# A change to a kernel

A Trainium2 kernel in raw Bass. Each change is traced through the code before it is run; then its result is given, and at the end why.

## The inputs

From the reference program:

~~~python
kernel_name = 'mk_gnn_resnorm_d1_gnn_r8_4d3c3c'
~~~

The reference program's inputs, by name, type and shape:

~~~text
x: float32 [6250, 256]
src: int32 [206250]
dst: int32 [206250]
L0_gnn_W_gc: float32 [256, 256]
L0_gnn_b_gc: float32 [256]
L0_gnn_W_res: float32 [256, 256]
L0_gnn_b_res: float32 [256]
L0_gnn_Wg: float32 [256, 64]
L0_gnn_bg: float32 [64]
L0_gnn_w1: float32 [64, 256, 512]
L0_gnn_b1: float32 [64, 512]
L0_gnn_w2: float32 [64, 512, 256]
L0_gnn_b2: float32 [64, 256]
L0_gnn_gamma: float32 [256]
L0_gnn_beta: float32 [256]
~~~

## The kernel

This version passes the check below. Parts that the changes do not touch are left out, as marked.

~~~python
from contextlib import ExitStack
import concourse.bass as bass
from concourse import mybir
ALU = mybir.AluOpType
ACT = mybir.ActivationFunctionType
AX = mybir.AxisListType
F32 = mybir.dt.float32
F32R = mybir.dt.float32r
BF16 = mybir.dt.bfloat16
I32 = mybir.dt.int32
U32 = mybir.dt.uint32
ds = bass.ds
P = 128
# ... lines 14 to 17 left out
HC = 16
ROW = 256
WN = 2
WB = 8
OHB = 4
NOWHERE = 1 << 20
SC = 8
def gnn_kernel(nc, x, src, dst, W_gc, b_gc, W_res, b_res, Wg, bg, w1, b1, w2, b2, gamma, beta, out):
    N, D = x.shape
    E = src.shape[0]
# ... lines 28 to 30 left out
    NB = -(-N // P)
    NPAD = NB * P
    TAIL = N - (NB - 1) * P
    EC = E // P
    EREST = E - EC * P
    NHG = -(-(EC + 1) // HC)
    LEAD = 5
    NROW = -(-E // ROW)
    PADROWS = -(-(NROW * ROW + P) // (P * SC)) * (P * SC) // ROW
    EPAD = PADROWS * ROW
    NSG = EPAD // (P * SC)
    NWT = -(-(NB * P // WN) // P)
    WPB = P // WN
    BPB = WPB // WB
    WV = WN * NB
    LROWS = CAP + P
    NSLOT = NEXP * LROWS
    TMAX = (2 * N + NEXP * (P - 1)) // P + 1
# ... lines 49 to 54 left out
    NPC = NB // BLK7
    assert NB % BLK7 == 0 and (NB - 1) % (2 * BPG) == 0 and NPAIR * 2 + 1 == NB and NPAIR % 2 == 0
    assert NHG % 2 == 1 and NROW % 2 == 0 and BPB == 2 * OHB and NB % 2 == 1 and NHG // 2 - LEAD < NB and WV * 4 <= 512
# ... lines 58 to 66 left out
    with ExitStack() as ctx:
        def sb(name, shape, dt=F32):
            return ctx.enter_context(nc.sbuf_tensor(name, shape, dt))
        def sem(name):
            return ctx.enter_context(nc.semaphore(name))
        with nc.sbuf_tensor("parts_r", [P, NB * 2 * D], F32R) as parts_r:
            parts = parts_r[:, :].rearrange("p (b d) -> p b d", b=NB)
        big = sb("big", [P, NB * 2 * D])
        G = big[:, :].rearrange("p (b d) -> p b d", b=NB)
        F = big[:, 0:NB * D].rearrange("p (b d) -> p b d", b=NB)
        FB = NB * D
        ybuf = big[:, FB:FB + 2 * BPG * 2 * D].rearrange("p (s b k d) -> p s b k d", s=2, b=BPG, k=2)
# ... lines 79 to 85 stand in the diff
        def part(at, words):
            return work[:, at:at + words]
        OH1, OH2 = WB * P // 2, WB * WV // 2
        oh_lo = [part(AW + s * OH1, OH1).bitcast(BF16).rearrange("p (v w) -> p v w", w=WB) for s in range(OHB)]
        oh_v = [part(AW + OHB * OH1 + s * OH2, OH2).bitcast(BF16).rearrange("p (v w) -> p v w", w=WB) for s in range(OHB)]
# ... lines 91 to 97 stand in the diff
        iota_hi16 = part(2 * EW + HB1, HB2).bitcast(BF16).rearrange("p (v c) -> p v c", c=HC)
        A1 = 2 * EW + HB1 + HB2
        bases_i = work[0:1, A1:A1 + NROW].bitcast(I32)
        bases_f = work[0:1, A1:A1 + NROW]
        spare = part(A1 + NROW, NROW // 2).bitcast(BF16)
        pick = part(A1, 4 * P).rearrange("p (m n) -> p m n", m=4)
        A2 = AW - NWT * ROW
        found = part(A2, NWT * ROW).bitcast(I32).rearrange("p (t c) -> p t c", t=NWT)
        dst_w = part(A2, NWT * P).bitcast(I32).rearrange("p (t c) -> p t c", t=NWT)
        src_w = part(A2 + NWT * P, NWT * P).bitcast(I32).rearrange("p (t c) -> p t c", t=NWT)
        rel_w = part(A2, NWT * P).rearrange("p (t c) -> p t c", t=NWT)
        low_w = part(A2 + NWT * P, NWT * P).rearrange("p (t c) -> p t c", t=NWT)
        hi_w = part(0, NWT * P).bitcast(I32).rearrange("p (t c) -> p t c", t=NWT)
        padlist = part(A2, NSLOT // P * 4).bitcast(I32).rearrange("p (r c) -> p r c", c=4)
# ... lines 112 to 118 stand in the diff
        slow_hot = part(AW + SC * D, SC * P).rearrange("p (c n) -> p c n", c=SC)
        assert SC * (D + P) <= OHW and 2 * BLK7 <= NB
        w1s = part(0, RING * K * H).rearrange("p (s k h) -> p s k h", s=RING, k=K)
        w2s = big[:, FB:FB + RING * HK * D].rearrange("p (s k d) -> p s k d", s=RING, k=HK)
        b2s = big[:, FB + RING * HK * D:FB + RING * (HK + 1) * D].rearrange("p (s d) -> p s d", s=RING)
        T0 = RING * K * H
        xg = part(T0, RING * D).rearrange("p (s d) -> p s d", s=RING)
        T1 = T0 + RING * D
        xT = part(T1, 2 * D).rearrange("p (s k n) -> p s k n", s=2, k=K)
        T2 = T1 + 2 * D
        h1 = part(T2, 2 * H).rearrange("p (s k n) -> p s k n", s=2, k=HK)
        T3 = T2 + 2 * H
        hs = part(T3, 2 * H).rearrange("p (s h) -> p s h", s=2)
        T4 = T3 + 2 * H
        yo = part(T4, RING * D).rearrange("p (s d) -> p s d", s=RING)
        T5 = T4 + RING * D
        b1_s = work[0:NEXP, T5:T5 + H]
        assert T5 + H <= AW + OHW and T5 >= AW and FB + RING * (HK + 1) * D <= NB * 2 * D
        NWIN = NWT * P
# ... lines 138 to 145 stand in the diff
        iota_lo = sb("iota_lo", [P, P, WB], BF16)
        iota_v = sb("iota_v", [P, WV, WB], BF16)
        iota_i = sb("iota_i", [P, 128], I32)
        pcol_i = sb("pcol_i", [P, 1], I32)
        win_i = sb("win_i", [P, NWT], I32)
        iota = sb("iota", [P, 192])
        pcol = sb("pcol", [P, 1])
        pcols = sb("pcols", [P, 4])
        ident = sb("ident", [P, P])
        onesf = sb("onesf", [P, P])
        zeros = sb("zeros", [P, D])
# ... lines 157 to 159 left out
        first_w = sb("first_w", [P, NWT])
        below = sb("below", [P, 3, NWT])
        signs = sb("signs", [P, 5, NWT])
        row_w = sb("row_w", [P, NWT], I32)
        edge_w = sb("edge_w", [P, NWT], I32)
        deg_w = sb("deg_w", [P, WN, NWT])
        held = sb("held", [P, 1])
        general_f = sb("general_f", [1, 1])
        general = sb("general", [1, 1], I32)
# ... lines 169 to 172 left out
        degs = sb("degs", [P, 2, NB])
        rs_out = sb("rs_out", [P, NB])
        rs_in = sb("rs_in", [P, 2 * NWT])
# ... lines 176 to 191 left out
        both = sb("both", [P, 2, 2, NEXP], BF16)
        before = sb("before", [P, 2, NEXP], BF16)
# ... lines 194 to 212 left out
        banks = ctx.enter_context(nc.psum_tensor("banks", [P, 8, 512], F32))
        bank = [banks[:, i, :] for i in range(8)]
        hist_ps = bank[0][:, 0:NB]
        prod_ps = [bank[1], bank[2]]
        fT_ps = bank[3][:, 0:K * P].rearrange("p (k n) -> p k n", k=K)
        bases_ps = banks[:, 4:6, 0:NROW // 2]
        small = bank[4]
        turned_ps = [bank[6 + m].rearrange("p (t n) -> p t n", t=4) for m in range(2)]
# ... lines 221 to 234 left out
        hist_ready, hist_used, hist_done = sem("hist_ready"), sem("hist_used"), sem("hist_done")
        deg_clipped, deg_root, rs_ready = sem("deg_clipped"), sem("deg_root"), sem("rs_ready")
        f_staged, fT_summed, fT_ready = sem("f_staged"), sem("fT_summed"), sem("fT_ready")
        bias_ready, multiplied, prod_copied = sem("bias_ready"), sem("multiplied"), sem("prod_copied")
        res_out = [sem(f"res_out{j}") for j in range(NPC)]
# ... lines 240 to 243 left out
        digits_ready, digits_turned, edges_ready = sem("digits_ready"), sem("digits_turned"), sem("edges_ready")
        deg_ready, deg_placed, general_ready, blocks_ready = sem("deg_ready"), sem("deg_placed"), sem("general_ready"), sem("blocks_ready")
# ... lines 246 to 271 left out
        block = ctx.enter_context(nc.Block())
        def x_out_total(parity):
            return 16 * sum(j % 2 == parity for j in range(NPAIR + 1))
        def list_out_total(parity):
            return sum(2 * (2 if j < NPAIR else 1) for j in range(NPAIR + 1) if j % 2 == parity)
        def blocks(a, b0, n):
            return a[b0 * P:(b0 + n) * P, :].rearrange("(b p) d -> p b d", p=P)
        def blocks_of(j):
            return 1 if isinstance(j, int) and j == NPAIR else 2
        def rows_of(j):
            return TAIL if isinstance(j, int) and j == NPAIR else P
# ... lines 283 to 290 stand in the diff
            sp.dma_start(bases_i[:, 0:NROW - 1], dst[0:(NROW - 1) * ROW].rearrange("(r c) -> r c", c=ROW)[:, 0:1].rearrange("r c -> c r"),
                         allow_slow_non_contiguous=True).then_inc(bases_in, 16)
            sp.dma_start(bases_i[:, NROW - 1:NROW], dst[(NROW - 1) * ROW:(NROW - 1) * ROW + 1].rearrange("(p c) -> p c", p=1)).then_inc(bases_in, 16)
            sp.wait_ge(tails_set, 1)
            sp.dma_start(src_i[0:EREST, EC:EC + 1], src[EC * P:E].rearrange("(p c) -> p c", c=1)).then_inc(src_in, 16)
            for m, (a, flat) in enumerate(((dst, dst_flat), (src, src_flat))):
                sp.dma_start(flat[0:EC * P].rearrange("(p c) -> p c", p=P), a[0:EC * P].rearrange("(p c) -> p c", p=P)).then_inc(pads_out, 16)
                sp.dma_start(flat[EC * P:E].rearrange("(p c) -> p c", p=1), a[EC * P:E].rearrange("(p c) -> p c", p=1)).then_inc(pads_out, 16)
                sp.dma_start(flat[E:EPAD].rearrange("(p c) -> p c", p=1), padends[:, m, :]).then_inc(pads_out, 16)
            sp.dma_start(G[:, 0:2 * BLK7, D:2 * D], blocks(x, 0, 2 * BLK7)).then_inc(feats_in, 16)
# ... lines 301 to 304 left out
            for j in range(NPC):
                sp.wait_ge(prod_copied, (j + 1) * BLK7 + 2)
                sp.dma_start(blocks(restab, j * BLK7, BLK7), G[:, j * BLK7:(j + 1) * BLK7, D:2 * D]).then_inc(res_out[j], 16)
            for j in range(NPC):
# ... lines 309 to 314 left out
            sp.wait_ge(general_ready, 1)
            is_general = sp.value_load(general[0:1, 0:1], min_val=0, max_val=1)
            with sp.If(is_general > 0):
                for j in range(NPC):
                    sp.wait_ge(piece_ready, j + 1)
                    sp.dma_start(blocks(htab, j * BLK7, BLK7), piece[j % 2]).then_inc(piece_out[j % 2], 16)
                with sp.Fori(0, NSG) as g:
# ... lines 322 to 324 left out
                with sp.Fori(0, NB) as b:
# ... lines 326 to 329 left out
                    sp.wait_ge(general_ready, 1)
# ... lines 331 to 336 left out
            sp.wait_ge(prod_copied, NB + 2)
            for s in range(2):
                load_res(s, s, 2)
            with sp.Fori(0, NPAIR // 2 - 1) as i:
# ... lines 341 to 353 left out
            last = sp.value_load(last_i[0:1, 0:1], min_val=1, max_val=TMAX)
            with sp.Fori(0, TLOOP // RING) as i:
                for s in range(RING):
                    t = i * RING + s
                    with sp.If(t < last + 1):
                        code = sp.value_load(tile_i[0:1, 0, ds(t, 1)], min_val=0, max_val=(8 * NEXP * RING) - 1)
# ... lines 360 to 367 left out
                        with sp.If(j == 0):
# ... lines 369 to 374 left out
                        with sp.Else():
                            sp.sem_inc(w_in[s], 48)
            n_tiles = sp.snap(last)
# ... lines 378 to 382 left out
            with sp.Fori(0, NFG // 2) as i:
# ... lines 384 to 407 left out
        def _(pool):
            pool.iota(iota_i[:, :], [[1, 128]], base=0, channel_multiplier=0)
            pool.iota(win_i[:, :], [[WN * P, NWT]], base=0, channel_multiplier=WN)
# ... lines 411 to 416 left out
            for t in range(NWT):
                pool.indirect_dma_start(found[:, t, :], None, dstpad, bass.IndirectOffsetOnAxis(ap=row_w[:, t:t + 1], axis=0)).then_inc(found_in, 16)
            pool.wait_ge(edge_ready, 1)
            for ends, flat, done in ((dst_w, dst_flat, dst_w_in), (src_w, src_flat, src_w_in)):
                for t in range(NWT):
                    pool.indirect_dma_start(ends[:, t, :], None, flat.rearrange("(n o) -> n o", o=1),
                                            bass.IndirectOffsetOnAxis(ap=edge_w[:, t:t + 1], axis=0)).then_inc(done, 16)
            pool.wait_ge(general_ready, 1)
            is_general = pool.value_load(general[0:1, 0:1], min_val=0, max_val=1)
            with pool.If(is_general > 0):
                for s in range(2):
                    pool.wait_ge(piece_out[s], 16 * sum(j % 2 == s for j in range(NPC)))
                with pool.Fori(0, NSG) as g:
                    loaded = pool.to_reg(g * 32 + 32)
                    pool.wait_ge(general_ready, 1)
# ... lines 432 to 447 left out
            with pool.Fori(0, NPAIR // 2) as i:
# ... lines 449 to 454 left out
            last = pool.value_load(last_i[0:1, 0:1], min_val=1, max_val=TMAX)
            def fetch(t, i, s):
                with pool.If(t < last + 1):
# ... lines 458 to 465 left out
            with pool.Fori(0, TLOOP // RING) as i:
                for s in range(RING):
                    t = i * RING + s
                    with pool.If(t < last):
# ... lines 470 to 482 left out
        def _(act):
            for m, w in enumerate((W_gc, W_res)):
# ... lines 485 to 491 left out
            nc.scalar.preload_act_table(ACT.Sign)
            def stage_feats(b):
                if not isinstance(b, int) or b > 0:
                    act.wait_ge(fT_summed, b)
                nc.scalar.copy(fblk, G[:, ds(b, 1), D:2 * D].rearrange("p b d -> p (b d)")).then_inc(f_staged, 1)
            def turn_feats(b, s):
                act.wait_ge(fT_summed, b + 1)
                nc.scalar.copy(fT[s], fT_ps).then_inc(fT_ready, 1)
            def copy_product(b, s):
                act.wait_ge(multiplied, b + 1)
                nc.scalar.copy(G[:, ds(b, 1), :].rearrange("p b d -> p (b d)"), prod_ps[s]).then_inc(prod_copied, 1)
            def feats_step(b, s):
                if not isinstance(b, int) or b > 0:
                    copy_product(b - 1, 1 - s)
                if not isinstance(b, int) or b + 1 < NB:
                    turn_feats(b + 1, 1 - s)
                if not isinstance(b, int) or b + 2 < NB:
                    stage_feats(b + 2)
            def share(b, first, n):
                return range((b - first) * NWT // n, (b - first + 1) * NWT // n)
            act.wait_ge(bases_ready, 1)
            for t in range(NWT):
                at = (spare[:, 0:NROW].rearrange("p (h r) -> p h r", h=2), banks[:, 1:3, 0:NROW // 2], banks[:, 6:8, 0:NROW // 2])[t % 3]
# ... lines 515 to 522 left out
            for b in range(2):
                feats_step(b, b)
            with act.Fori(1, B_FOUND[0] // 2) as i:
                for s in range(2):
                    feats_step(i * 2 + s, s)
            act.wait_ge(found_in, 16 * NWT)
            first, n = B_FOUND
            for b in range(first, first + n):
                feats_step(b, b % 2)
                for t in share(b, first, n):
                    count_below(found[:, t, :], found[:, t, :], below[:, 0, t:t + 1], signs[:, 1, t:t + 1])
            act.drain().then_inc(found_counted, 1)
            with act.Fori((first + n) // 2, B_WINDOW[0] // 2) as i:
                for s in range(2):
                    feats_step(i * 2 + s, s)
            act.wait_ge(dst_w_in, 16 * NWT)
            def count_window(t):
                tile = dst_w[:, ds(t, 1), :].rearrange("p t c -> p (t c)")
                act.drain()
                for m in range(3):
                    count_below(spare[:, m * P:(m + 1) * P], tile, below[:, m, ds(t, 1)], signs[:, 2 + m, ds(t, 1)])
            first, n = B_WINDOW
            for b in range(first, first + n):
                feats_step(b, b % 2)
# ... lines 547 to 581 stand in the diff
                act.wait_ge(general_ready, 1)
                act.wait_ge(built, n * BPB + (i + OHB + 1))
                nc.scalar.copy(counts[h][:, :, i * WB * WN:(i + 1) * WB * WN].rearrange("p b (h w) -> p h w b", h=2),
                               built_ps[i % 2][:, :, 0:WB * WV // 2].rearrange("p h (w b) -> p h w b", b=NB)).then_inc(evacuated, 1)
            def turn_x(j, nb):
                act.wait_ge(x_turned, j + 1)
                nc.scalar.copy(xTp[:, 0:nb], xT_ps[:, 0:nb]).then_inc(xT_ready, 1)
            def gate_exp(j, s, nb):
                act.wait_ge(gap_ready, j + 1)
                nc.scalar.activation(egap[:, s, 0:nb], gap[:, s, 0:nb], ACT.Exp).then_inc(egap_ready, 1)
            def step(j, s):
                before_it = not isinstance(j, int) or j > 0
                for h in range(2):
                    for i in range(BPB):
                        evacuate(j * 2 + (h + 1), 1 - h, i)
                        if (h, i) == (0, 1) and before_it:
# ... lines 598 to 607 stand in the diff
                for s in range(2):
                    step(i * 2 + s, s)
            turn_x(NPAIR - 1, 2)
            gate_exp(NPAIR - 1, (NPAIR - 1) % 2, 2)
            turn_x(NPAIR, 1)
            gate_exp(NPAIR, NPAIR % 2, 1)
            act.dma_start(b1_s, b1).then_inc(b1_in, 16)
            act.wait_ge(b1_turned, 1)
            nc.scalar.copy(b1T[:, :, :], bank[7][:, 0:HK * NEXP].rearrange("p (k e) -> p k e", k=HK)).then_inc(b1_ready, 1)
            act.wait_ge(tiles_ready, 1)
            act.drain()
            last = act.value_load(last_i[0:1, 0:1], min_val=1, max_val=TMAX)
            nc.scalar.preload_act_table(ACT.Gelu)
            def turned(t, s):
                act.wait_ge(h_done, t + 1)
                act.wait_ge(tx_done, t + (RING + 1))
                nc.scalar.copy(xT[:, s % 2], tx_ps[s % 2]).then_inc(tx_ready, 1)
            def gelu(t, s):
                code = act.value_load(tile_i[0:1, 0, ds(t, 1)], min_val=0, max_val=(8 * NEXP * RING) - 1)
# ... lines 627 to 635 left out
            with act.Fori(0, TLOOP // RING) as i:
                for s in range(1, RING + 1):
                    t = i * RING + s
                    with act.If(t < last):
                        turned(t + 1, s + 1)
                        gelu(t - 1, s - 1)
                    with act.Else():
                        with act.If(t < last + 1):
# ... lines 644 to 651 left out
            nc.scalar.activation(scale[:, :], mean[:, :], ACT.Sqrt, bias=eps_c[:, :]).then_inc(root_ready, 1)
            for g in range(NFG + 1):
                q, n = (P, BPG) if g < NFG else (TAIL, 1)
                act.wait_ge(lnvar_ready, g + 1)
                nc.scalar.activation(inv[0:q, 0:n], moments[0:q, 0:n, 1], ACT.Sqrt, bias=eps_c[0:q, :]).then_inc(lnroot_ready, 1)
        @block.tensor
        def _(pe):
            pe.wait_ge(consts, 1)
            pe.sem_inc(hist_used, 2)
            pe.sem_inc(built, OHB)
# ... lines 662 to 667 left out
            for m in range(2):
                last = pe.matmul(bases_ps[:, m, :], onesf[0:1, :], bases_f[:, m * (NROW // 2):(m + 1) * (NROW // 2)], start=True, stop=True)
            last.then_inc(bases_ready, 1)
            def count(g, s):
                pe.wait_ge(hist_ready, g + 1)
                for c in range(HC):
                    last = pe.matmul(hist_ps, hist_lo[s][:, :, c], hist_hi[s][:, :, c], start=False, stop=False, skip_group_check=True)
                last.then_inc(hist_used, 1)
            def turn_feats(b):
                if not isinstance(b, int) or b > 0:
                    pe.wait_ge(weights_in, NW)
                    pe.wait_ge(fT_ready, b)
                pe.wait_ge(weights_in, NW)
                pe.wait_ge(f_staged, b + 1)
                for k in range(K):
                    m = pe.transpose(fT_ps[:, k, :], fblk[:, k * P:(k + 1) * P], ident[:, :])
                m.then_inc(fT_summed, 1)
            def multiply(b, s):
                pe.wait_ge(bias_ready, 1)
                pe.wait_ge(fT_ready, b + 1)
                pe.wait_ge(prod_copied, b + 1)
                for m in range(2):
                    for k in range(K):
# ... lines 691 to 733 stand in the diff
                with pe.Fori(0, NSG) as g:
                    gathered = pe.to_reg(g * (16 * SC) + 16 * SC)
                    pe.wait_ge(general_ready, 1)
                    pe.wait_ge(slow_rows_in, gathered)
                    with pe.Fori(0, NB) as b:
                        pe.wait_ge(general_ready, 1)
                        pe.wait_ge(slow_hot_ready, g * NB + (b + 1))
                        for c in range(SC):
                            pe.matmul(slow_ps[:, 0:D], slow_hot[:, c, :], slow_rows[:, c, :], start=(c == 0), stop=(c == SC - 1))
                        for c in range(SC):
                            last = pe.matmul(slow_ps[:, D:D + 1], slow_hot[:, c, :], onesf[:, 0:1], start=(c == 0), stop=(c == SC - 1))
                        last.then_inc(slow_summed, 1)
            def build(n, i):
                pe.wait_ge(general_ready, 1)
                pe.wait_ge(onehot_ready, n * BPB + (i + 1))
                pe.wait_ge(evacuated, n * BPB + (i + 1))
                for w in range(WB):
                    at = (w % 4) * WV
                    last = pe.matmul(built_ps[i % 2][:, w // 4, at:at + WV], oh_lo[i % OHB][:, :, w], oh_v[i % OHB][:, :, w], start=True, stop=True)
                last.then_inc(built, 1)
            def add_up(n, h, q):
                if q == 0:
                    pe.wait_ge(general_ready, 1)
                    pe.wait_ge(evacuated, n * BPB + (BPB + 2))
                    pe.wait_ge(x_made, n + 1)
                for b in fifth(q):
                    if isinstance(n, int) and n == 0 and (b == fifth(q)[0] or b % BLK7 == 0):
                        pe.wait_ge(split, b // BLK7 + 1)
                    last = pe.matmul(agg_ps[h], counts[h][:, b, :], parts[:, b, :], start=(b == 0), stop=(b == NB - 1))
                if q == 4:
                    last.then_inc(summed, 1)
            def turn_x(j, s, nb):
                pe.wait_ge(general_ready, 1)
                pe.wait_ge(x_made, j * 2 + (nb + 2))
                for b in range(nb):
                    for k in range(K):
                        m = pe.transpose(xT_ps[:, b, k, :], pair_x[s][:, b, k * P:(k + 1) * P], ident[:, :])
                m.then_inc(x_turned, 1)
            def score(j, nb):
                pe.wait_ge(general_ready, 1)
                if not isinstance(j, int) or j > 0:
# ... lines 775 to 780 left out
            def ranks(j, s, nb, valid):
                pe.wait_ge(general_ready, 1)
# ... lines 783 to 789 left out
            def step(j, s):
                before_it = not isinstance(j, int) or j > 0
                for h in range(2):
                    for q in range(5):
                        add_up(j * 2 + h, h, q)
                        for i in range(min(2 * q, BPB), min(2 * q + 2, BPB)):
                            build(j * 2 + (h + 1), i)
                        if before_it:
                            if (h, q) == (0, 0):
                                turn_x(j - 1, 1 - s, 2)
                            if (h, q) == (0, 1):
# ... lines 801 to 806 stand in the diff
                step(j, j)
            with pe.Fori(1, NPAIR // 2) as i:
                for s in range(2):
                    step(i * 2 + s, s)
            add_up(NB - 1, 0, 0)
            turn_x(NPAIR - 1, (NPAIR - 1) % 2, 2)
            add_up(NB - 1, 0, 1)
            score(NPAIR - 1, 2)
            for q in range(2, 5):
                add_up(NB - 1, 0, q)
# ... lines 817 to 822 left out
            pe.matmul(small[0:NEXP, 0:1], before[:, (NPAIR + 1) % 2, :], ones_b[:, 0:1], start=True, stop=True).then_inc(tables, 1)
            for k in range(HK):
                m = pe.transpose(bank[7][:, k * NEXP:(k + 1) * NEXP], b1_s[:, k * P:(k + 1) * P], ident[0:NEXP, 0:NEXP])
# ... lines 826 to 829 left out
            pe.matmul(bank[2][0:1, 0:TMAX], onesf[0:NEXP, 0:1], ended[:, 0:TMAX], start=True, stop=True)
            pe.matmul(bank[3][0:1, 0:TMAX], cntc[:, 1:2], ended[:, 0:TMAX], start=True, stop=True)
            pe.matmul(bank[5][0:1, 0:TMAX], cntc[:, 3:4], ended[:, 0:TMAX], start=True, stop=True)
            pe.matmul(bank[6][0:1, 0:1], cntc[:, 1:2], onesf[0:NEXP, 0:1], start=True, stop=True).then_inc(tables, 1)
            pe.wait_ge(tiles_ready, 1)
            pe.wait_ge(b1_ready, 1)
            last = pe.value_load(last_i[0:1, 0:1], min_val=1, max_val=TMAX)
            def turn(t, i, s):
# ... lines 838 to 840 left out
                for k in range(K):
                    m = pe.transpose(tx_ps[s % 2][:, k, :], xg[:, s % RING, k * P:(k + 1) * P], ident[:, :])
                m.then_inc(tx_done, 1)
            def slots_of(t):
                code = pe.value_load(tile_i[0:1, 1, ds(t, 1)], min_val=0, max_val=RING * RING - 1)
# ... lines 846 to 855 left out
            def turn_h(t, s):
# ... lines 857 to 859 left out
                for k in range(HK):
                    m = pe.transpose(hT_ps[s % 2][:, k, :], hs[:, s % 2, k * P:(k + 1) * P], ident[:, :])
# ... lines 862 to 874 left out
            with pe.Fori(0, TLOOP // RING) as i:
                for s in range(1, RING + 1):
                    t = i * RING + s
                    with pe.If(t < last):
# ... lines 879 to 883 left out
                    with pe.Else():
                        with pe.If(t < last + 1):
# ... lines 886 to 888 left out
            def over_nodes(ps, ready, get, used=None):
                pe.matmul(ps, onesf[:, :], zeros[:, :], start=True, stop=False, skip_group_check=True)
                for g in range(NFG + 1):
                    pe.wait_ge(ready, g + 1)
                    q, n = (P, BPG) if g < NFG else (TAIL, 1)
                    for b in range(n):
                        m = pe.matmul(ps, onesf[0:q, :], get(g, b, q), start=False, stop=(g == NFG), skip_group_check=True)
                    if used is not None and g < NFG:
# ... lines 897 to 901 left out
            pe.matmul(sum_ps, onesf[:, :], zeros[:, :], start=True, stop=False, skip_group_check=True)
            for g in range(NFG + 1):
                pe.wait_ge(y_summed, g + 3)
                q, n = (P, BPG) if g < NFG else (TAIL, 1)
                for b in range(n):
                    m = pe.matmul(sum_ps, onesf[0:q, :], y_at(g, b, q), start=False, stop=(g == NFG), skip_group_check=True)
# ... lines 908 to 910 left out
        def _(dve):
            dve.memset(src_i[:, EC:EW], N)
# ... lines 913 to 916 left out
            dve.memset(onesf[:, :], 1.0)
# ... lines 918 to 930 left out
            dve.tensor_scalar(ident[:, :], iota[:, 0:P], pcol[:, :], None, ALU.is_equal)
# ... lines 932 to 934 left out
            dve.sem_inc(prod_copied, 2)
# ... lines 936 to 942 left out
            dve.tensor_copy(iota_lo16[:, :, :], iota[:, 0:P].unsqueeze(2).to_broadcast([P, P, HC]))
            dve.tensor_copy(iota_hi16[:, :, :], iota[:, 0:NB].unsqueeze(2).to_broadcast([P, NB, HC]))
# ... lines 945 to 948 left out
            src_g = src_i.rearrange("p (g c) -> p g c", g=NHG)
            digit_g = digit_i.rearrange("p (g c) -> p g c", g=NHG)
            dve.tensor_scalar(digit_g, src_g, P - 1, None, ALU.bitwise_and)
            dve.drain()
            dve.tensor_copy(src_lo[:, :, :], digit_g)
# ... lines 954 to 956 left out
            dve.tensor_copy(src_hi[:, :, :], digit_g)
            dve.drain()
            def count(g, s):
                dve.wait_ge(hist_used, g + 1)
                dve.tensor_tensor(hist_lo[s], src_lo[:, ds(g, 1), :].to_broadcast([P, P, HC]), iota_lo16[:, :, :], ALU.is_equal)
                dve.tensor_tensor(hist_hi[s], src_hi[:, ds(g, 1), :].to_broadcast([P, NB, HC]), iota_hi16[:, :, :], ALU.is_equal
                                  ).then_inc(hist_ready, 1)
            def count_pairs(first, end):
                with dve.Fori(first, end) as i:
                    for s in range(2):
                        count(i * 2 + s, s)
            count_pairs(0, 1)
# ... lines 969 to 971 left out
            count_pairs(1, G_ROW)
            dve.wait_ge(rows_counted, 1)
            dve.tensor_scalar(signs[:, 0, :], signs[:, 0, :], 0.5, NROW / 2 - 1.0, ALU.mult, ALU.add)
# ... lines 975 to 977 left out
            count_pairs(G_ROW, G_EDGE)
# ... lines 979 to 983 left out
            count_pairs(G_EDGE, G_DIGITS)
            dve.tensor_copy(iota_lo[:, :, :], iota[:, 0:P].unsqueeze(2).to_broadcast([P, P, WB]))
            dve.tensor_copy(iota_v[:, :, :], iota[:, 0:WV].unsqueeze(2).to_broadcast([P, WV, WB]))
            dve.tensor_scalar(tri_b[:, :], iota[:, 0:P], pcol[:, :], None, ALU.is_gt)
            dve.tensor_scalar(tri_eq[:, :], iota[:, 0:P], pcol[:, :], None, ALU.is_ge)
            for m in range(4):
                dve.tensor_scalar(pcols[:, m:m + 1], pcol[:, :], float(WN), float(m % WN - (m // WN) * P), ALU.mult, ALU.add)
            dve.drain()
            for m in range(4):
                dve.tensor_scalar(pick[:, m, :], iota[:, 0:P], pcols[:, m:m + 1], 0.5, ALU.is_equal, ALU.mult)
            dve.wait_ge(window_counted, 1)
            dve.wait_ge(src_w_in, 16 * NWT)
            dve.tensor_scalar(hi_w, src_w, P.bit_length() - 1, None, ALU.logical_shift_right)
            dve.tensor_tensor(rel_w, dst_w, first_w[:, :].unsqueeze(2).to_broadcast([P, NWT, P]), ALU.subtract)
            dve.drain()
            dve.scalar_tensor_tensor(low_w, hi_w, float(-P), src_w, ALU.mult, ALU.add)
            dve.scalar_tensor_tensor(rel_w, rel_w, float(NB), hi_w, ALU.mult, ALU.add)
            dve.drain().then_inc(digits_ready, 1)
            dve.tensor_tensor(deg_w[:, :, :], signs[:, 3:5, :], signs[:, 2:4, :], ALU.subtract)
# ... lines 1003 to 1015 stand in the diff
            dve.tensor_scalar(general_f[:, :], small[0:1, 64:65], 2.0 * E, None, ALU.is_lt)
# ... lines 1017 to 1040 stand in the diff
                for j in range(NPC):
                    if j >= 2:
                        dve.wait_ge(piece_out[j % 2], 16 * (j // 2))
                    b = slice(j * BLK7, (j + 1) * BLK7)
                    dve.tensor_tensor(piece[j % 2], parts[:, b, 0:D].bitcast(F32), parts[:, b, D:2 * D].bitcast(F32), ALU.add
                                      ).then_inc(piece_ready, 1)
                for s in range(2):
                    dve.wait_ge(piece_out[s], 16 * sum(j % 2 == s for j in range(NPC)))
                dve.memset(slow_sums, 0.0)
                dve.memset(degs[:, 1, :], 0.0)
                dve.drain().then_inc(slow_used, 1)
                with dve.Fori(0, NSG) as g:
# ... lines 1053 to 1055 left out
                    with dve.Fori(0, NB) as b:
# ... lines 1057 to 1061 left out
                        dve.tensor_tensor(degs[:, 1, ds(b, 1)], degs[:, 1, ds(b, 1)], slow_ps[:, D:D + 1], ALU.add)
# ... lines 1063 to 1065 left out
                dve.tensor_scalar(degs[:, 1, :], degs[:, 1, :], 1.0, None, ALU.max).then_inc(deg_clipped, 1)
                dve.wait_ge(deg_root, 3)
                dve.reciprocal(rs_in[:, 0:NB], rs_in[:, 0:NB])
                dve.drain()
                with dve.Fori(0, NB) as b:
                    dve.wait_ge(slow_res_in, b * 16 + 16)
                    dve.scalar_tensor_tensor(fblk, slow_sums[:, ds(b, 1), :].rearrange("p b d -> p (b d)"), rs_in[:, ds(b, 1)], fblk,
                                             ALU.mult, ALU.add).then_inc(slow_added, 1)
                dve.memset(edge_v, -1.0)
                dve.drain()
                for i in range(BPB):
                    one_hots(0, i)
# ... lines 1078 to 1084 stand in the diff
                dve.wait_ge(res_in[s], half * 16 + 16)
                if not isinstance(j, int) or j >= 2:
                    dve.wait_ge(x_out[s], half * 16)
                at, rs = pair_x[s][:, h, :], rs_in[:, ds(n, 1)]
                dve.scalar_tensor_tensor(at, agg_ps[h][:, 0:D], rs, res_buf[s][:, h, :], ALU.mult, ALU.add)
                dve.drain()
                dve.scalar_tensor_tensor(at, agg_ps[h][:, D:2 * D], rs, at, ALU.mult, ALU.add).then_inc(x_made, 1)
            def choose(j, s, nb, valid):
                dve.wait_ge(logits_done, j + 1)
                dve.tensor_tensor(logit[:, 0:nb], logit_ps[:, 0:nb], bg_s[:, :].unsqueeze(1).to_broadcast([P, nb, NEXP]), ALU.add)
# ... lines 1095 to 1110 left out
                if not isinstance(j, int) or j > 0:
# ... lines 1112 to 1118 left out
            def place(j, s, nb):
# ... lines 1120 to 1130 left out
                if not isinstance(j, int) or j >= 2:
# ... lines 1132 to 1134 left out
                dve.reciprocal(gates[:, :, 0], gap[:, s, 0:nb])
# ... lines 1136 to 1142 left out
            def list_before(j, s):
                n = (j - s) // 2 if isinstance(j, int) else j_half[0]
                return n * 64
            j_half = [0]
            def step(j, s, half):
                after, first = j - 1, isinstance(j, int) and j == 0
                half_after = after // 2 if isinstance(j, int) else (half if s == 1 else half - 1)
                if not first:
# ... lines 1151 to 1153 left out
                if not first:
# ... lines 1155 to 1159 left out
                make_x(j * 2, j, s, 0, j // 2 if isinstance(j, int) else half)
                for i in range(2, 6):
                    one_hots(j * 2 + 2, i)
                if not first:
# ... lines 1164 to 1167 left out
                if not isinstance(j, int) or j < NPAIR - 1:
# ... lines 1169 to 1176 left out
            with dve.Fori(1, NPAIR // 2 - 1) as i:
# ... lines 1178 to 1189 left out
            dve.tensor_scalar(cntc[:, 0:1], small[0:NEXP, 0:1], float(CAP), float(P - 1), ALU.min, ALU.add)
# ... lines 1191 to 1224 left out
            last = dve.value_load(last_i[0:1, 0:1], min_val=1, max_val=TMAX)
# ... lines 1226 to 1229 left out
            def result(t, i, s):
                code = dve.value_load(tile_i[0:1, 0, ds(t, 1)], min_val=0, max_val=(8 * NEXP * RING) - 1)
# ... lines 1232 to 1238 left out
            with dve.Fori(0, TLOOP // RING) as i:
                for s in range(1, RING + 1):
                    t = i * RING + s
                    with dve.If(t < last):
                        copy_h(t, s)
                        result(t - 1, i, s - 1)
                    with dve.Else():
                        with dve.If(t < last + 1):
# ... lines 1247 to 1265 left out
            dve.reciprocal(scale[:, :], scale[:, :])
# ... lines 1267 to 1269 left out
            for g in range(NFG + 1):
# ... lines 1271 to 1284 left out
                dve.reciprocal(inv[0:q, 0:n], inv[0:q, 0:n])
# ... lines 1286 to 1309 left out
~~~

## The check

Each version is built for the chip and then run in the instruction-level simulator with its race detector on. The run must end, and the outputs must be finite and agree with the reference within bounds. A version can fail by a data race, a semaphore race, a deadlock, NaN or inf, wrong values, a read of memory that it has not written, or a refusal by the build. The simulator fills memory that was never written with NaN and refuses most reads of bytes that still belong to an earlier tile. The race detector takes semaphore waits and drains, with what follows from them, as order. Queue order serves between TensorE's matmuls and transposes, except in the row-tile case below; on another engine it does not order a compute instruction's write after an earlier compute instruction's read, whatever the distance. It also counts as data races, when nothing orders them, two engines on one PSUM bank and 32-partition quadrant, reads included; two matmuls from different row tiles of one tiling mode into one bank and quadrant; and two Pool instructions in which different Q7 cores both read or both write the same 16 partitions, the cores being counted from each operand's start partition. A wait on an engine's compute instruction covers its earlier compute instructions. Most reads of SBUF or PSUM bytes last written under another tensor's name are refused, padding included.

## Change 1, to the kernel above

~~~diff
--- before.py
+++ after.py
@@ -79,7 +79,8 @@
         sqbuf = big[:, FB:FB + 2 * BPG * D].rearrange("p (s b d) -> p s b d", s=2, b=BPG)
         fbuf = big[:, FB + 2 * BPG * 2 * D:FB + 3 * BPG * 2 * D].rearrange("p (s b d) -> p s b d", s=2, b=BPG)
         AW = 2 * NB * P
-        OHW = OHB * WB * (P + WV) // 2
+        EW = NHG * HC
+        OHW = max(OHB * WB * (P + WV), 2 * HC * (P + NB) + EW) // 2
         with nc.sbuf_tensor("counts_r", [P, AW], F32R) as counts_r:
             counts = [counts_r[:, h * NB * P:(h + 1) * NB * P].rearrange("p (b n) -> p b n", b=NB) for h in range(2)]
         work = sb("work", [P, AW + OHW])
@@ -91,7 +92,6 @@
         HB1, HB2 = HC * P // 2, HC * NB // 2
         hist_lo = [part(AW + s * HB1, HB1).bitcast(BF16).rearrange("p (v c) -> p v c", c=HC) for s in range(2)]
         hist_hi = [part(AW + 2 * HB1 + s * HB2, HB2).bitcast(BF16).rearrange("p (v c) -> p v c", c=HC) for s in range(2)]
-        EW = NHG * HC
         src_i = part(0, EW).bitcast(I32)
         digit_i = part(EW, EW).bitcast(I32)
         iota_lo16 = part(2 * EW, HB1).bitcast(BF16).rearrange("p (v c) -> p v c", c=HC)
@@ -112,7 +112,7 @@
         A3 = A2 + NSLOT // P * 4
         PADS = EPAD - E
         padends = work[0:1, A3:A3 + 2 * PADS].bitcast(I32).rearrange("p (m c) -> p m c", m=2)
-        assert A1 + NROW + NROW // 2 <= A2 and A3 + 2 * PADS <= AW and 2 * (HB1 + HB2) <= OHW and NWT * P <= A2
+        assert A1 + NROW + NROW // 2 <= A2 and A3 + 2 * PADS <= AW and 2 * (HB1 + HB2) + EW // 2 <= OHW and NWT * P <= A2
         piece = [part(s * BLK7 * D, BLK7 * D).rearrange("p (b d) -> p b d", b=BLK7) for s in range(2)]
         slow_sums = part(0, NB * D).rearrange("p (b d) -> p b d", b=NB)
         slow_rows = part(AW, SC * D).rearrange("p (c d) -> p c d", c=SC)
@@ -138,8 +138,8 @@
         edge = sb("edge", [P, NWIN])
         edge_lo = edge[:, 0:NWIN // 2].bitcast(BF16)
         edge_v = edge[:, NWIN // 2:NWIN].bitcast(BF16)
-        src_lo = edge[:, 0:EW // 2].bitcast(BF16).rearrange("p (g c) -> p g c", g=NHG)
-        src_hi = edge[:, NWIN // 2:NWIN // 2 + EW // 2].bitcast(BF16).rearrange("p (g c) -> p g c", g=NHG)
+        src_lo = sb("src_lo", [P, NHG, HC], BF16)
+        src_hi = part(AW + 2 * (HB1 + HB2), EW // 2).bitcast(BF16).rearrange("p (g c) -> p g c", g=NHG)
         ended = edge[0:NEXP, 0:192]
         tile_f = edge[0:1, 192:192 + 4 * 192].rearrange("p (r t) -> p r t", r=4)
         tile_i = edge[0:1, 960:960 + 2 * 192].bitcast(I32).rearrange("p (r t) -> p r t", r=2)
@@ -283,8 +283,10 @@
         def fifth(q):
             return range(-(-q * NB // 5), -(-(q + 1) * NB // 5))
         NW = 16 * 8
-        B_FOUND, B_WINDOW = (10, 6), (26, 12)
-        G_ROW, G_EDGE, G_DIGITS = 6, 21, 46
+        B_FOUND, B_WINDOW = (10, 4), (24, 10)
+        G_ROW, G_EDGE, G_DIGITS, G_DEG = 6, 20, 41, 45
+        NTG = -(-NWT // 4)
+        assert (G_DIGITS - LEAD) % 2 == 0 and G_DIGITS + NTG <= NB and 2 * NB < NHG and sum(B_WINDOW) <= G_DIGITS - LEAD
         @block.sync
         def _(sp):
             sp.dma_start(src_i[:, 0:EC], src[0:EC * P].rearrange("(p c) -> p c", p=P)).then_inc(src_in, 16)
@@ -547,35 +549,28 @@
                 for t in share(b, first, n):
                     count_window(t)
             act.drain().then_inc(window_counted, 1)
-            with act.Fori((first + n) // 2, NB // 2 - 1) as i:
-                for s in range(2):
-                    feats_step(i * 2 + s, s)
-            for b in range(NB - 3, NB):
+            for b in range(first + n, NB):
                 feats_step(b, b % 2)
+                if 0 <= b - G_DIGITS < NTG:
+                    t = (b - G_DIGITS) * 4
+                    n = min(4, NWT - t)
+                    for m, v in enumerate((edge_lo, edge_v)):
+                        act.wait_ge(digits_turned, 2 * (t // 4) + m + 1)
+                        nc.scalar.copy(v[:, t * P:(t + n) * P].rearrange("p (t n) -> p t n", t=n), turned_ps[m][:, 0:n, :]).then_inc(edges_ready, 1)
             copy_product(NB - 1, (NB - 1) % 2)
+            nc.scalar.preload_act_table(ACT.Sqrt)
             act.wait_ge(deg_clipped, 1)
+            nc.scalar.activation(rs_in[:, :], rs_in[:, :], ACT.Sqrt).then_inc(deg_root, 1)
+            act.wait_ge(general_ready, 1)
+            is_general = act.value_load(general[0:1, 0:1], min_val=0, max_val=1)
+            act.wait_ge(deg_clipped, 2)
             nc.scalar.activation(rs_out[:, :], degs[:, 0, :], ACT.Sqrt).then_inc(deg_root, 1)
             def upper_part(j):
                 act.wait_ge(res_out[j], 16)
+                act.wait_ge(rs_ready, 1)
                 for b in range(j * BLK7, (j + 1) * BLK7):
                     m = nc.scalar.activation(parts[:, b, D:2 * D], G[:, b, 0:D], ACT.Copy, scale=rs_out[:, b:b + 1])
                 m.then_inc(upper_ready, 1)
-            for t in range(0, NWT, 4):
-                n = min(4, NWT - t)
-                for m, v in enumerate((edge_lo, edge_v)):
-                    act.wait_ge(digits_turned, 2 * (t // 4) + m + 1)
-                    nc.scalar.copy(v[:, t * P:(t + n) * P].rearrange("p (t n) -> p t n", t=n), turned_ps[m][:, 0:n, :]).then_inc(edges_ready, 1)
-            act.wait_ge(deg_clipped, 2)
-            nc.scalar.activation(rs_in[:, :], rs_in[:, :], ACT.Sqrt).then_inc(deg_root, 1)
-            act.wait_ge(rs_ready, 1)
-            act.drain()
-            for j in range(NPC):
-                upper_part(j)
-            act.wait_ge(general_ready, 1)
-            is_general = act.value_load(general[0:1, 0:1], min_val=0, max_val=1)
-            with act.If(is_general > 0):
-                act.wait_ge(deg_clipped, 3)
-                nc.scalar.activation(rs_in[:, 0:NB], degs[:, 1, :], ACT.Sqrt).then_inc(deg_root, 1)
             def evacuate(n, h, i):
                 if i == 0:
                     act.wait_ge(summed, n + 1)
@@ -598,10 +593,21 @@
                             turn_x(j - 1, 2)
                         if (h, i) == (1, 1) and before_it:
                             gate_exp(j - 1, 1 - s, 2)
-            act.drain()
+            with act.If(is_general > 0):
+                for j in range(NPC):
+                    upper_part(j)
+                act.wait_ge(deg_clipped, 3)
+                nc.scalar.activation(rs_in[:, 0:NB], degs[:, 1, :], ACT.Sqrt).then_inc(deg_root, 1)
+                for i in range(BPB):
+                    evacuate(0, 0, i)
+            with act.Else():
+                for i in range(BPB):
+                    evacuate(0, 0, i)
+                    if i % 2 == 0:
+                        upper_part(i // 2)
+                for j in range(BPB // 2, NPC):
+                    upper_part(j)
             nc.scalar.preload_act_table(ACT.Exp)
-            for i in range(BPB):
-                evacuate(0, 0, i)
             for j in range(2):
                 step(j, j)
             with act.Fori(1, NPAIR // 2) as i:
@@ -691,43 +697,48 @@
                         last = pe.matmul(prod_ps[s][:, m * D:(m + 1) * D], fT[s][:, k, :], Wx_s[:, k, m, :], start=(k == 0), stop=(m == 0 and k == K - 1))
                 last = pe.matmul(prod_ps[s][:, D:2 * D], onesf[0:1, :], bias_x[0:1, 0, :], start=False, stop=True)
                 last.then_inc(multiplied, 1)
-            def feats_step(b, s):
-                counted = not isinstance(b, int) or b < NHG // 2 - LEAD
+            def feats_step(b, s, pair=None):
                 if not isinstance(b, int) or b + 1 < NB:
                     turn_feats(b + 1)
-                if counted:
-                    count(b * 2 + 2 * LEAD, 0)
+                if pair is not None:
+                    count(pair * 2, 0)
                 multiply(b, s)
-                if counted:
-                    count(b * 2 + (2 * LEAD + 1), 1)
+                if pair is not None:
+                    count(pair * 2 + 1, 1)
+            def turn_digits(t):
+                pe.wait_ge(digits_ready, 1)
+                for m, v in enumerate((low_w, rel_w)):
+                    if t > 0:
+                        pe.wait_ge(edges_ready, 2 * (t // 4 - 1) + m + 1)
+                    for q in range(min(4, NWT - t)):
+                        last = pe.transpose(turned_ps[m][:, q, :], v[:, t + q, :], ident[:, :])
+                    last.then_inc(digits_turned, 1)
+            def place_degrees():
+                pe.wait_ge(deg_ready, 1)
+                for h in range(2):
+                    for s in range(WN):
+                        pe.matmul(small[:, h * 32:h * 32 + NWT], pick[:, h * WN + s, :], deg_w[:, s, :], start=(s == 0), stop=(s == WN - 1))
+                pe.matmul(small[0:1, 64:65], held[:, :], onesf[:, 0:1], start=True, stop=True).then_inc(deg_placed, 1)
             pe.matmul(hist_ps, zeros[:, 0:P], zeros[:, 0:NB], start=True, stop=False, skip_group_check=True)
             with pe.Fori(0, LEAD) as i:
                 for s in range(2):
                     count(i * 2 + s, s)
             pe.wait_ge(weights_in, NW)
             turn_feats(0)
-            with pe.Fori(0, (NHG // 2 - LEAD) // 2) as i:
+            with pe.Fori(0, (G_DIGITS - LEAD) // 2) as i:
                 for s in range(2):
-                    feats_step(i * 2 + s, s)
-            for b in range((NHG // 2 - LEAD) // 2 * 2, NHG // 2 - LEAD):
+                    feats_step(i * 2 + s, s, i * 2 + (s + LEAD))
+            for b in range(G_DIGITS - LEAD, G_DIGITS):
                 feats_step(b, b % 2)
-            count(NHG - 1, 0)
-            for b in range(NHG // 2 - LEAD, NB):
-                feats_step(b, b % 2)
+            for b in range(G_DIGITS, NB):
+                feats_step(b, b % 2, b)
+                if b - G_DIGITS < NTG:
+                    turn_digits((b - G_DIGITS) * 4)
+                if b == G_DIGITS:
+                    place_degrees()
+            for g in range(2 * NB, NHG):
+                count(g, g % 2)
             pe.matmul(hist_ps, zeros[:, 0:P], zeros[:, 0:NB], start=False, stop=True, skip_group_check=True).then_inc(hist_done, 1)
-            pe.wait_ge(digits_ready, 1)
-            for t in range(0, NWT, 4):
-                for m, v in enumerate((low_w, rel_w)):
-                    if t > 0:
-                        pe.wait_ge(edges_ready, 2 * (t // 4 - 1) + m + 1)
-                    for q in range(min(4, NWT - t)):
-                        last = pe.transpose(turned_ps[m][:, q, :], v[:, t + q, :], ident[:, :])
-                    last.then_inc(digits_turned, 1)
-            pe.wait_ge(deg_ready, 1)
-            for h in range(2):
-                for s in range(WN):
-                    pe.matmul(small[:, h * 32:h * 32 + NWT], pick[:, h * WN + s, :], deg_w[:, s, :], start=(s == 0), stop=(s == WN - 1))
-            pe.matmul(small[0:1, 64:65], held[:, :], onesf[:, 0:1], start=True, stop=True).then_inc(deg_placed, 1)
             pe.wait_ge(general_ready, 1)
             is_general = pe.value_load(general[0:1, 0:1], min_val=0, max_val=1)
             with pe.If(is_general > 0):
@@ -801,6 +812,7 @@
                                 score(j - 1, 2)
                             if (h, q) == (1, 0):
                                 ranks(j - 1, 1 - s, 2, P)
+            pe.wait_ge(prod_copied, NB + 2)
             for i in range(BPB):
                 build(0, i)
             for j in range(2):
@@ -1003,13 +1015,7 @@
             dve.drain()
             dve.tensor_reduce(held[:, :], deg_w[:, :, :], AX.XY, ALU.add)
             dve.drain().then_inc(deg_ready, 1)
-            count_pairs(G_DIGITS, NHG // 2)
-            count(NHG - 1, 0)
-            dve.wait_ge(hist_done, 1)
-            dve.tensor_scalar(degs[:, 0, :], hist_ps, 1.0, None, ALU.max).then_inc(deg_clipped, 1)
-            dve.wait_ge(deg_root, 1)
-            dve.reciprocal(rs_out[:, :], rs_out[:, :])
-            dve.drain().then_inc(rs_ready, 1)
+            count_pairs(G_DIGITS, G_DEG)
             dve.wait_ge(deg_placed, 1)
             dve.tensor_scalar(rs_in[:, :].rearrange("p (t h) -> p h t", h=2), small[:, 0:64].rearrange("p (h t) -> p h t", h=2)[:, :, 0:NWT],
                               1.0, None, ALU.max).then_inc(deg_clipped, 1)
@@ -1017,24 +1023,31 @@
             dve.drain()
             dve.tensor_copy(general[:, :], general_f[:, :])
             dve.drain().then_inc(general_ready, 1)
+            count_pairs(G_DEG, NHG // 2)
+            count(NHG - 1, 0)
+            is_general = dve.value_load(general[0:1, 0:1], min_val=0, max_val=1)
+            dve.wait_ge(hist_done, 1)
+            dve.tensor_scalar(degs[:, 0, :], hist_ps, 1.0, None, ALU.max).then_inc(deg_clipped, 1)
+            def reciprocals():
+                dve.wait_ge(deg_root, 2)
+                dve.reciprocal(rs_in[:, :], rs_in[:, :])
+                dve.reciprocal(rs_out[:, :], rs_out[:, :])
+                dve.drain().then_inc(rs_ready, 1)
             def lower_part(j):
                 dve.wait_ge(upper_ready, j + 1)
                 for b in range(j * BLK7, (j + 1) * BLK7):
                     m = dve.scalar_tensor_tensor(parts[:, b, 0:D], G[:, b, 0:D], rs_out[:, b:b + 1], parts[:, b, D:2 * D].bitcast(F32),
                                                  ALU.mult, ALU.subtract)
                 m.then_inc(split, 1)
-            dve.wait_ge(deg_root, 2)
-            dve.reciprocal(rs_in[:, :], rs_in[:, :])
-            dve.wait_ge(edges_ready, 2 * -(-NWT // 4))
-            dve.drain()
             def one_hots(n, i):
                 first = n * WPB + i * WB
                 dve.wait_ge(built, n * BPB + (i + 1))
                 dve.tensor_tensor(oh_lo[i % OHB], edge_lo[:, ds(first, WB)].unsqueeze(1).to_broadcast([P, P, WB]), iota_lo[:, :, :], ALU.is_equal)
                 dve.tensor_tensor(oh_v[i % OHB], edge_v[:, ds(first, WB)].unsqueeze(1).to_broadcast([P, WV, WB]), iota_v[:, :, :], ALU.is_equal
                                   ).then_inc(onehot_ready, 1)
-            is_general = dve.value_load(general[0:1, 0:1], min_val=0, max_val=1)
+            dve.wait_ge(edges_ready, 2 * NTG)
             with dve.If(is_general > 0):
+                reciprocals()
                 for j in range(NPC):
                     lower_part(j)
                 dve.drain()
@@ -1078,7 +1091,11 @@
             with dve.Else():
                 for i in range(BPB):
                     one_hots(0, i)
-                for j in range(NPC):
+                    if i == 1:
+                        reciprocals()
+                    if i >= OHB:
+                        lower_part(i - OHB)
+                for j in range(BPB - OHB, NPC):
                     lower_part(j)
             def make_x(n, j, s, h, half):
                 dve.wait_ge(summed, n + 3)
~~~

### Trace

1. Hunks, in order.
 - `EW` moves up and `OHW` becomes a max.
 - The assert over the `work` tail gains `EW // 2`.
 - `src_lo` becomes its own tensor. `src_hi` moves from `edge` to `work` at `AW + 2 * (HB1 + HB2)`.
 - `B_FOUND`, `B_WINDOW` and the `G_*` splits change, and `G_DEG`, `NTG` and an assert are added.
 - ACT: edge copies (banks 6, 7) move into the feature loop. The order of the two square roots swaps. `upper_part` interleaves with `evacuate(0, 0, i)`. Two drains go.
 - PE: counts are re-paired, and digit turns and degree placing (bank 4) move into the loop. A wait on `prod_copied` is added before `build`.
 - DVE: `general` is made before the last counts, the histogram is read after it, and `reciprocals` and `lower_part` interleave with `one_hots`.

2. Sizes. `NB` is odd, 4k+1 and a multiple of `BLK7`, and `WV * 4 <= 512` gives `NB <= 64`. NB = 49 fits, with BLK7 = 7, NPC = 7, NWT = 25, BPB = 8. The new assert wants 2·49 = 98 < NHG. Is that true? `hi_w = part(0, NWT * P)` is 3200 words and was written while counts still read `iota_lo16` at `2 * EW`. The passing values therefore need 32·NHG ≥ 3200, so with odd NHG it is 101 or more. NTG = 7, 41 + 7 = 48 ≤ 49, 41 − 5 = 36 is even, 24 + 10 = 34 ≤ 36. All terms hold.

3. Space, taking NHG = 101. EW = 1616 and HB1 + HB2 = 1024 + 392 = 1416. The old OHW is 32·226/2 = 3616; the new one is (5664 + 1616)/2 = 3640. The assert 2832 + 808 = 3640 holds with equality. `src_lo` adds 3232 bytes. Tensor lines are left out, so the total cannot be formed; the growth is about 3.3 KB a partition.

4. New names. `src_lo[:, :, :]` and `src_hi` are written by DVE, with a `dve.drain()` before `count`. Does anything overwrite `src_hi` while it is read? Its bytes are shared with `oh_lo`/`oh_v` and `slow_hot`, written by DVE's later one-hots. Queue order alone would not protect that write after the reads. The last count raises `hist_ready`, PE waits on it, PE raises `hist_done`, and `dve.wait_ge(hist_done, 1)` precedes every `one_hots`. The same chain covers `hist_lo`/`hist_hi`.

5. Count numbering. PE's prologue does counts 0..9. The Fori runs i = 0..17 with pair = b + 5: b = 0 gives counts 10 and 11, b = 17 gives 44 and 45, b = 35 gives 80 and 81. b = 36..40 count nothing, b = 41 gives 82 and 83, b = 48 gives 96 and 97, then 98..NHG−1 follow with slot `g % 2`. DVE makes pairs 0, 1..5, 6..19, 20..40, 41..44, 45 up to NHG//2, then NHG−1 in slot 0. The order and parity agree.

6. ACT blocks: 0, 1; 2..9; 10..13; 14..23; 24..33; 34..48. Each appears once. The variable `n` is reassigned inside the loop over `range(first + n, NB)`, but the range is already evaluated.

7. Could the window phase lock? DVE waits `window_counted` after count 81. ACT's step 33 needs PE's `turn_feats(34)`, at the start of PE step 33, where PE has needed only counts up to 75. `dst_w_in` needs `edge_ready`, after DVE's count 39, which needs PE's count 37 at b = 13. `found_counted` needs only PE's `turn_feats(14)`. No cycle.

8. Digit phase. PE step 41: `turn_feats(42)`, counts 82 and 83, `turn_digits(0)`, `place_degrees`. ACT after `feats_step(41)` waits `digits_turned` 1 and 2, having already staged block 43, which PE step 42 needs. PE's `turn_digits(4)` waits `edges_ready` 1 and 2 for banks 6 and 7. The last one, t = 24 at b = 47, waits 11 and 12, given by ACT at b = 46. DVE's count 89 wants `hist_used` 90, so PE count 87 at b = 43, and `deg_placed` came at b = 41. It moves on.

9. Do early edge copies clobber anything? They write `edge_lo`/`edge_v`, where the source digits used to be. Those digits now live elsewhere, so DVE's remaining counts do not touch `edge`. PE's bank 4 writes follow `deg_ready`, long after the row counting ended, and DVE reads them after `deg_placed`.

10. `general_ready` now precedes the histogram read. Might PE overwrite bank 0, or Pool write `slow_rows` over `hist_lo`, too soon? `build` waits `onehot_ready`, raised by DVE after it read `hist_ps` and after `edges_ready, 2 * NTG` = 14. That covers banks 0, 6 and 7. ACT's last product and `fT` reads are covered by the new `pe.wait_ge(prod_copied, NB + 2)`: 2 + 49 = 51 increments, reachable. Pool's slow path waits `piece_out`, fed by `piece_ready`, after `hist_done`. SP's residual loads have left-out destinations and are not judged.

11. Square roots. `deg_clipped` 1 is now `rs_in`, 2 is `degs[:, 0, :]`, 3 the general case; ACT's waits match. `reciprocals` waits `deg_root, 2`, drains, and raises `rs_ready`. `upper_part` waits `rs_ready`, so the removed drain is replaced by a real cross-engine order. DVE's `value_load` of `general` follows the drain that raised `general_ready`.

12. Interleave, Else branch. DVE's one-hots 0..3 pass on the initial `built` of 4; reciprocals come after i = 1. ACT's evacuate 0 needs `built` 5, which is build 0. DVE i = 4 needs upper 0: evacuate 0 then `rs_ready`, both available. i = 5 needs upper 1, after evacuate 2, build 2. i = 6 needs upper 2, after evacuate 4, build 4, one-hot 4 done. i = 7 needs upper 3, after evacuate 6, build 6, one-hot 6 done. Parts 4..6 follow evacuate 7. No cycle. In the If branch ACT makes all uppers before DVE needs them, and evacuates after `deg_clipped` 3.

13. Does `evacuate` into `counts[0]`, without the old drain, race with ACT's own earlier use of `spare` and `dst_w`? `window_counted` reaches DVE, then `onehot_ready`, `built`, and back to ACT, so those accesses are ordered. DVE's reads of `iota_lo16` and PE's reads of `low_w` precede the same `built`. `upper_part` reads G blocks ACT wrote; `prod_copied`, SP's DMA and `res_out[j]` order them, and the overwrite of the residual half as well.

14. Weighing. No printed line gives a fault. The riskiest new access is DVE's one-hot write over `src_hi`, closed by `dve.wait_ge(hist_done, 1)`; next is PE's early build, closed by the `prod_copied` wait. What remains open is the SBUF total and the left-out aliases. The forecast is a pass.

Verdict before the run: it passes the check (chance of passing: 84 in 100).

### Result

The version passed the check.

## Why change 1 passed

A near version failed with a data race:

~~~text
PsumBankConflict: PSUM bank conflict (core 0): PE WRITE(banks) and the earlier Activation READ(banks) both use PSUM bank 1, partitions 0-31, and nothing orders them: the earlier instruction is Activation instruction #294 and engine PE is only synchronized with Activation instructions through #292.
Prior Instruction I-2289 : ACT TensorCopy wait:S[multiplied]>=49 out=[dt.float32@big_set+24576:[[25088, 128], [1, 512]]] in=[dt.float32@banks_set+512:[[4096, 128], [1, 512]]]  update:S[prod_copied]++1
[cut]
~~~

From that version to this one:

~~~diff
--- before.py
+++ after.py
@@ -813,4 +813,5 @@
                             if (h, q) == (1, 0):
                                 ranks(j - 1, 1 - s, 2, P)
+            pe.wait_ge(prod_copied, NB + 2)
             for i in range(BPB):
                 build(0, i)
~~~

The easiest place to break is PE's first `build(0, i)`. In DVE's Else branch the one-hots 0 and 1 now run before `reciprocals()`. In the earlier kernel `dve.wait_ge(deg_root, 1)` stood before every `one_hots`. ACT raised `deg_root` only after `copy_product(NB - 1, ...)`, so `onehot_ready` carried the last product reads to PE.

After the change the latest waits that the first one-hots in that branch stand behind are `hist_done` and `edges_ready, 2 * NTG`; their wait on `built` is met by its initial 4. The last edge copy is at b = 47. ACT's copies of products 47 and 48 come after it. PE's own `multiply(48)` waits `prod_copied` 49, which with the initial 2 covers copies up to 46.

The near version lacked `pe.wait_ge(prod_copied, NB + 2)`. Its message names a PE write to bank 1 against the ACT copy waiting `multiplied>=49`. That copy is product 48, written at 24576 = 48 · 512. PE is synchronized only through #292 while the copy is #294, which fits edge copy, product 47, product 48 (likely numbering). The PE instruction is cut, and the placement of `built_ps` is left out, so `build` is the likely writer.

The added wait asks for 51 = 2 + 49, so it covers both copies. The rule, one PSUM bank and 32-partition quadrant for two engines only when ordered, is in the check, the message and the Trainium skill's PSUM page. That page reports `PSUM_COLLISION` on trn2. Neither version has a chip run shown.

The trace in hindsight. The forecast was right. Step 10 decided it: the new `prod_copied` wait at 51 covers ACT's last products, the pair the near version raced on. Step 14 ranked the `src_hi` overwrite above it; the near run shows that the product reads were the exposed place.

Step 7 is false in "`found_counted` needs only PE's `turn_feats(14)`": ACT also waits `found_in, 16 * NWT`, which is 400. No cycle follows.

Step 4 is false in naming `oh_lo` among the bytes shared with `src_hi`: `oh_lo` ends at `AW + 2048`, while `src_hi` starts at `AW + 2832`. Only `oh_v` and `slow_hot` share its bytes, and the chain over `hist_done` still orders the one-hot writes. Step 11 leaves out that `act.wait_ge(rs_ready, 1)` stood before that drain in the earlier kernel too; there `rs_ready` followed only `deg_root` 1, and now it follows `deg_root` 2.

The counts in steps 3, 5, 6, 8 and 12 recompute. NB = 49 was inferred and is confirmed by `multiplied>=49`. BLK7 = 7 stays inferred. The pass settles the open SBUF total for the build, and the left-out aliases only for the branches that the simulator ran. Steps 7, 10 and 12 lean on left-out lines for `edge_ready`, the banks of `built_ps`, and the initial `evacuated` and `summed` values.

To carry over. When a change starts work earlier by moving it ahead of a semaphore wait, list which reads that wait had ordered on other engines. For reused PSUM banks, check that a remaining or new wait reaches the last reader, not the reader two blocks back.
